# A change to a kernel

A Trainium2 kernel in raw Bass. Each change is traced through the code before it is run; then its result is given, and at the end why.

## The inputs

From the reference program:

~~~python
kernel_name = 'mk_dlrm_tower_d1_rec_r8_270b8a'
~~~

The reference program's inputs, by name, type and shape:

~~~text
dense_ctx: float32 [2048, 16]
ids: int32 [2048, 27]
tbl_0: float32 [12500, 128]
tbl_1: float32 [1250, 128]
tbl_2: float32 [1250, 128]
tbl_3: float32 [125000, 128]
tbl_4: float32 [1250, 128]
tbl_5: float32 [1000, 128]
tbl_6: float32 [12500, 128]
tbl_7: float32 [1250, 128]
tbl_8: float32 [1250, 128]
tbl_9: float32 [12500, 128]
tbl_10: float32 [1250, 128]
tbl_11: float32 [1000, 128]
tbl_12: float32 [12500, 128]
tbl_13: float32 [12500, 128]
tbl_14: float32 [1250, 128]
tbl_15: float32 [1000, 128]
tbl_16: float32 [12500, 128]
tbl_17: float32 [1000, 128]
tbl_18: float32 [1000, 128]
tbl_19: float32 [12500, 128]
tbl_20: float32 [1250, 128]
tbl_21: float32 [12500, 128]
tbl_22: float32 [1250, 128]
tbl_23: float32 [1250, 128]
tbl_24: float32 [1000, 128]
tbl_25: float32 [1000, 128]
tbl_26: float32 [1000, 128]
W_top1: float32 [367, 512]
b_top1: float32 [512]
W_top2: float32 [512, 256]
b_top2: float32 [256]
W_top3: float32 [256, 1]
~~~

## The kernel

This version passes the check below.

~~~python
import numpy as np
SAMPLES, DIM, FEATURES, DENSE = 2048, 128, 27, 16
TILE = 128
TILES = SAMPLES // TILE
UNIT_TILES = 2
UNIT = UNIT_TILES * TILE
UNITS = SAMPLES // UNIT
GROUPS, GROUP = 4, 32
HALF = GROUP // 2
PICKED_ROWS = {5: 1000, 11: 1000, 15: 1000, 17: 1000, 18: 1000, 24: 1000, 25: 1000, 26: 1000, 1: 1250, 2: 1250}
PICKED = list(PICKED_ROWS)
GATHERED = [f for f in range(FEATURES) if f not in PICKED]
NP, NG = len(PICKED), len(GATHERED)
ORDER = GATHERED + PICKED
CHUNKS = [-(-PICKED_ROWS[f] // 128) for f in PICKED]
FIRST = [sum(CHUNKS[:k]) for k in range(NP)]
ALL = sum(CHUNKS)
BUNCHES = 2
BUNCH = max(CHUNKS) // BUNCHES
PER_TILE = NP * BUNCHES // UNIT_TILES
EARLY = NP // 2 * BUNCHES
BEFORE_DOTS = 4
RING = 3
ID_SLOTS = 4
RAW = 4
SHIFTS = (FEATURES - 1) // 2
WRAPPED = FEATURES + SHIFTS
PARTS = 3
ANCHORS = FEATURES // PARTS
PAIRS = ANCHORS * SHIFTS
DENSE_IN = [11, 5, 0]
PART_ROWS = [PAIRS + d for d in DENSE_IN]
H1, H2 = 512, 256
H1C, H2C = H1 // 128, H2 // 128
MLP = H1C + H2C + 1
PER_BANK = 4
BANKFULS = [GATHERED[a:a + PER_BANK] for a in range(0, NG, PER_BANK)]
NB = len(BANKFULS)
TRIPS = [(2 * u, 2 * u + 2) for u in range(UNITS - 1)] + [(TILES - 2, TILES - 1), (TILES - 1, TILES)]
WHOLE = UNITS - 1
ZT_TILES = 4
def first_layer_rows():
    rows = []
    dense = FEATURES * (FEATURES - 1) // 2
    for part in range(PARTS):
        for i in range(part * ANCHORS, (part + 1) * ANCHORS):
            for k in range(1, SHIFTS + 1):
                a, b = sorted((ORDER[i], ORDER[(i + k) % FEATURES]))
                rows.append(b * (b - 1) // 2 + a)
        rows += range(dense, dense + DENSE_IN[part])
        dense += DENSE_IN[part]
        rows += [-1] * (128 - PART_ROWS[part])
    return np.array(rows)
def row_numbers():
    return np.concatenate([n * np.arange(128)[:, None] + np.arange(n)[None, :] for n in CHUNKS], axis=1)
def build(nc, ids, picked_ids, tables, picked_tables, denseT, w1, b1, w2, b2, w3, ident_in, row_of_in, zeros_in, out):
    from contextlib import ExitStack
    import concourse.bass as bass
    from concourse import mybir
    from concourse.alu_op_type import AluOpType as ALU
    F32, F32R, I32, U32 = mybir.dt.float32, mybir.dt.float32r, mybir.dt.int32, mybir.dt.uint32
    ACT = mybir.ActivationFunctionType
    ctx = ExitStack()
    with ctx:
        def sb(name, shape, dt=F32):
            return ctx.enter_context(nc.sbuf_tensor(name, shape, dt))
        def pb(name, banks=1):
            return ctx.enter_context(nc.psum_tensor(name, [128, 512] if banks == 1 else [128, banks, 512], F32))
        def sem(name):
            return ctx.enter_context(nc.semaphore(name))
        ident = sb("ident", [128, 128])
        row_of = sb("row_of", [128, ALL])
        index = sb("index", [128, TILES, FEATURES], I32)
        ids_of = sb("ids_of", [128, ID_SLOTS, UNIT], I32)
        rows = sb("rows", [128, 2, NG, DIM])
        hi = sb("hi", [128, ALL * DIM], F32R)
        lo = sb("lo", [128, ALL * DIM], F32R)
        onehot = sb("onehot", [128, RING, BUNCH, UNIT], F32R)
        pickedT = sb("pickedT", [128, 2, NP, UNIT])
        eT = sb("eT", [128, 2, TILE, FEATURES])
        pairs = sb("pairs", [128, WRAPPED, GROUP])
        packed = sb("packed", [128, FEATURES, SHIFTS])
        zT = sb("zT", [128, PARTS, ZT_TILES * TILE])
        w1s = sb("w1s", [128, PARTS, H1])
        w2s = sb("w2s", [128, H1C, H2])
        w3s = sb("w3s", [128, H2C])
        b1s = sb("b1s", [128, H1C])
        b2s = sb("b2s", [128, H2C])
        h1 = sb("h1", [128, H1C, UNIT])
        h2 = sb("h2", [128, H2C, UNIT])
        ys = sb("ys", [1, 2, UNIT])
        turned = [pb(f"turned{k}") for k in range(2)]
        dots = pb("dots", 2)
        pick = [pb(f"pick{k}") for k in range(2)]
        layer = pb("layer")
        zturn = pb("zturn")
        index_loaded = [sem("index_loaded_first"), sem("index_loaded_rest")]
        gathered = [[sem(f"gathered{k}_{j}") for j in range(NB)] for k in range(2)]
        ident_loaded, row_of_loaded = sem("ident_loaded"), sem("row_of_loaded")
        weights_loaded = sem("weights_loaded")
        table_loaded = [sem(f"table_loaded{k}") for k in range(NP)]
        ids_loaded = [sem(f"ids_loaded{k}") for k in range(ID_SLOTS)]
        hi_split, lo_split = sem("hi_split"), sem("lo_split")
        dots_cleared = sem("dots_cleared")
        turned_filled, turned_copied = sem("turned_filled"), sem("turned_copied")
        onehot_ready, onehot_used = sem("onehot_ready"), sem("onehot_used")
        pick_copied, picked_placed = sem("pick_copied"), sem("picked_placed")
        dots_filled, dots_regrouped = sem("dots_filled"), sem("dots_regrouped")
        pairs_packed = sem("pairs_packed")
        zturn_filled, zT_copied = sem("zturn_filled"), sem("zT_copied")
        dense_loaded = [sem(f"dense_loaded{k}") for k in range(2)]
        layer_filled, layer_copied = sem("layer_filled"), sem("layer_copied")
        y_stored, table_in = [sem(f"y_stored{k}") for k in range(2)], sem("table_in")
        raw_halves = [pickedT[:, 1, :, :].rearrange("p f b -> p (f b)"), eT[:, 1, :, :].rearrange("p b f -> p (b f)")]
        def raw_of(k):
            half, at = raw_halves[k % RAW // 2], k % 2 * max(CHUNKS) * DIM
            return half[:, at:at + CHUNKS[k] * DIM]
        def chunks_of(k):
            return slice(FIRST[k] * DIM, (FIRST[k] + CHUNKS[k]) * DIM)
        def bunch(i):
            u, k, part = i // (NP * BUNCHES), i // BUNCHES % NP, i % BUNCHES
            n = CHUNKS[k] // BUNCHES
            return u, k, range(FIRST[k] + part * n, FIRST[k] + (part + 1) * n)
        def trip_of_unit(u):
            return u if u < WHOLE else len(TRIPS) - 1
        def zT_columns(trip):
            t0, t1 = TRIPS[trip]
            return slice(t0 % ZT_TILES * TILE, (t0 % ZT_TILES + t1 - t0) * TILE)
        def layer_place(trip, m):
            t0, t1 = TRIPS[trip]
            bank = layer if trip < WHOLE else [layer, pick[0], pick[1]][(MLP * (trip - WHOLE) + m) % 3]
            return bank, (t1 - t0) * TILE
        BUNCHES_IN_ALL = UNITS * NP * BUNCHES
        block = ctx.enter_context(nc.Block())
        @block.gpsimd
        def _(pool):
            for n in range(TILES):
                if n < 2:
                    pool.wait_ge(index_loaded[n], 16)
                for a, f in enumerate(GATHERED):
                    if n >= 2 and a % PER_BANK == 0:
                        pool.wait_ge(turned_filled, NB * (n - 2) + a // PER_BANK + 1)
                    pool.indirect_dma_start(
                        rows[:, n % 2, a, :], None, tables[f],
                        bass.IndirectOffsetOnAxis(ap=index[:, n, f:f + 1].bitcast(U32), axis=0),
                    ).then_inc(gathered[n % 2][a // PER_BANK], 16)
        @block.sync
        def _(sp):
            by_tile = ids.rearrange("(n p) f -> p n f", p=TILE)
            def load_ids(i):
                u, k = i // NP, i % NP
                if i >= ID_SLOTS:
                    sp.wait_ge(onehot_ready, BUNCHES * (i - ID_SLOTS + 1))
                sp.dma_start(ids_of[:, i % ID_SLOTS, :],
                             picked_ids[k:k + 1, u * UNIT:(u + 1) * UNIT].partition_broadcast(128)
                             .rearrange("p o b -> p (o b)")).then_inc(ids_loaded[i % ID_SLOTS], 16)
            def load_dense(u):
                if u >= 2:
                    sp.wait_ge(layer_filled, MLP * (u - 2) + H1C)
                at = 0
                for part, d in enumerate(DENSE_IN):
                    if d:
                        sp.dma_start(zT[PAIRS:PAIRS + d, part, u % 2 * UNIT:(u % 2 + 1) * UNIT],
                                     denseT[at:at + d, u * UNIT:(u + 1) * UNIT]).then_inc(dense_loaded[u % 2], 16)
                        at += d
            def store_y(trip):
                t0, t1 = TRIPS[trip]
                sp.wait_ge(layer_copied, MLP * (trip + 1))
                sp.dma_start(out[t0 * TILE:t1 * TILE, :].rearrange("b o -> o b"),
                             ys[:, trip % 2, 0:(t1 - t0) * TILE]).then_inc(y_stored[trip % 2], 16)
            sp.dma_start(index[:, 0, :], by_tile[:, 0, :]).then_inc(index_loaded[0], 16)
            load_ids(0)
            sp.dma_start(raw_of(0), picked_tables[0]).then_inc(table_loaded[0], 16)
            sp.dma_start(index[:, 1:TILES, :], by_tile[:, 1:TILES, :]).then_inc(index_loaded[1], 16)
            for k in range(1, NP):
                if k < ID_SLOTS:
                    load_ids(k)
                elif k - 1 >= ID_SLOTS:
                    load_ids(k - 1)
                if k >= RAW:
                    sp.wait_ge(lo_split, k - RAW + 1)
                sp.dma_start(raw_of(k), picked_tables[k]).then_inc(table_loaded[k], 16)
            load_ids(NP - 1)
            sp.dma_start(w1s[:, :, :], w1.rearrange("(a r) n -> r a n", a=PARTS)).then_inc(weights_loaded, 16)
            sp.dma_start(w2s[:, :, :], w2.rearrange("(c p) n -> p c n", p=128)).then_inc(weights_loaded, 16)
            sp.dma_start(w3s[:, :], w3).then_inc(weights_loaded, 16)
            sp.dma_start(b1s[:, :], b1).then_inc(weights_loaded, 16)
            sp.dma_start(b2s[:, :], b2).then_inc(weights_loaded, 16)
            for part in range(1, PARTS):
                r = PART_ROWS[part]
                sp.dma_start(zT[r:128, part, :], zeros_in[0:128 - r, :]).then_inc(weights_loaded, 16)
            load_dense(0)
            load_dense(1)
            for u in range(1, UNITS):
                for k in range(NP):
                    load_ids(u * NP + k)
                    if k == NP // 2:
                        if u >= 2:
                            load_dense(u)
                        if u >= 3:
                            store_y(u - 3)
            for trip in range(UNITS - 3, len(TRIPS)):
                store_y(trip)
            for k in range(2):
                sp.wait_ge(y_stored[k], 16 * len(range(k, len(TRIPS), 2)))
        @block.scalar
        def _(act):
            act.dma_start(row_of[:, :], row_of_in).then_inc(row_of_loaded, 16)
            act.dma_start(ident[:, :], ident_in).then_inc(ident_loaded, 16)
            def split_high(k):
                act.wait_ge(table_loaded[k], 16)
                nc.scalar.copy(hi[:, chunks_of(k)], raw_of(k)).then_inc(hi_split, 1)
            def copy_turned(n, j):
                if j == 0 and n >= 2:
                    act.wait_ge(dots_filled, 2 * (n - 1))
                if j == 0 and n == 1:
                    act.wait_ge(lo_split, NP)
                act.wait_ge(turned_filled, NB * n + j + 1)
                a, fs = j * PER_BANK, len(BANKFULS[j])
                nc.scalar.copy(eT[:, n % 2, :, a:a + fs],
                               turned[(NB * n + j) % 2][:, 0:fs * TILE].rearrange("p (f b) -> p b f", f=fs))\
                  .then_inc(turned_copied, 1)
            picks_seen = [0]
            def copy_picks(count):
                for i in range(picks_seen[0], picks_seen[0] + count):
                    u, k, _ = bunch(i)
                    if i % BUNCHES == BUNCHES - 1:
                        if u >= 2 and k == 0:
                            act.wait_ge(picked_placed, UNIT_TILES * (u - 1))
                        act.wait_ge(onehot_used, i + 1)
                        nc.scalar.copy(pickedT[:, u % 2, k, :], pick[(u * NP + k) % 2][:, 0:UNIT])\
                          .then_inc(pick_copied, 1)
                picks_seen[0] += count
            def place_picked(n):
                u, t = n // UNIT_TILES, n % UNIT_TILES
                if n >= 2:
                    act.wait_ge(dots_filled, 2 * (n - 1))
                act.wait_ge(pick_copied, NP * (u + 1))
                nc.scalar.copy(eT[:, n % 2, :, NG:FEATURES],
                               pickedT[:, u % 2, :, t * TILE:(t + 1) * TILE].rearrange("p f b -> p b f"))\
                  .then_inc(picked_placed, 1)
            def pack(n):
                act.wait_ge(dots_regrouped, n + 1)
                if n >= 1:
                    act.wait_ge(zturn_filled, n)
                flat = pairs[:, :, :].rearrange("p j i -> p (j i)")
                by_anchor = bass.AP(flat.tensor, flat.offset + GROUP,
                                    [list(flat.ap[0]), [GROUP + 1, FEATURES], [GROUP, SHIFTS]])
                nc.scalar.copy(packed[:, :, :], by_anchor).then_inc(pairs_packed, 1)
            def copy_zT(n):
                act.wait_ge(zturn_filled, n + 1)
                if n >= ZT_TILES:
                    act.wait_ge(layer_filled, MLP * (n // UNIT_TILES - 2) + H1C)
                at = n % ZT_TILES * TILE
                nc.scalar.copy(zT[0:PAIRS, :, at:at + TILE],
                               zturn[0:PAIRS, 0:PARTS * TILE].rearrange("p (a b) -> p a b", a=PARTS))\
                  .then_inc(zT_copied, 1)
            def copy_layer(trip, m):
                act.wait_ge(layer_filled, MLP * trip + m + 1)
                bank, n = layer_place(trip, m)
                if m < H1C:
                    op = nc.scalar.activation(h1[:, m, 0:n], bank[:, 0:n], ACT.Relu, bias=b1s[:, m:m + 1])
                elif m < H1C + H2C:
                    op = nc.scalar.activation(h2[:, m - H1C, 0:n], bank[:, 0:n], ACT.Relu,
                                              bias=b2s[:, m - H1C:m - H1C + 1])
                else:
                    if trip >= 2:
                        act.wait_ge(y_stored[trip % 2], 16 * (trip // 2))
                    op = nc.scalar.copy(ys[:, trip % 2, 0:n], bank[0:1, 0:n])
                op.then_inc(layer_copied, 1)
            act.wait_ge(dots_cleared, 1)
            nc.scalar.copy(ys[:, 0, 0:1], dots[0:1, 0, 0:1]).then_inc(table_in, 1)
            for k in range(NP // 2):
                split_high(k)
                if k > 0:
                    copy_picks(BUNCHES)
            copy_picks(BUNCHES)
            split_high(NP // 2)
            split_high(NP // 2 + 1)
            for n in range(TILES - 1):
                u = n // 2 - 1
                copy_turned(n, 0)
                copy_picks(2)
                if n % 2 == 1 and u >= 0:
                    copy_layer(u, 1)
                elif u >= 1:
                    copy_layer(u - 1, 5)
                copy_turned(n, 1)
                if n == 0:
                    split_high(NP // 2 + 2)
                copy_picks(2)
                if n % 2 == 1 and u >= 0:
                    copy_layer(u, 2)
                elif u >= 1:
                    copy_layer(u - 1, 6)
                copy_turned(n, 2)
                if n == 0:
                    split_high(NP // 2 + 3)
                copy_picks(2)
                if n % 2 == 1 and u >= 0:
                    copy_layer(u, 3)
                copy_turned(n, 3)
                if n == 0:
                    split_high(NP // 2 + 4)
                else:
                    pack(n - 1)
                copy_picks(2)
                if n == 0:
                    act.wait_ge(weights_loaded, 16 * (PARTS + 4))
                else:
                    copy_zT(n - 1)
                if n % 2 == 1:
                    place_picked(n)
                    if u >= 0:
                        copy_layer(u, 4)
                copy_turned(n, 4)
                copy_picks(2)
                if n % 2 == 0:
                    place_picked(n)
                    if u >= 0:
                        copy_layer(u, 0)
            n, u = TILES - 1, WHOLE - 1
            copy_turned(n, 0)
            copy_layer(u, 1)
            copy_layer(u, 2)
            place_picked(n)
            copy_layer(u, 3)
            copy_layer(u, 4)
            copy_turned(n, 1)
            pack(n - 1)
            copy_zT(n - 1)
            for m in range(5, MLP):
                copy_layer(u, m)
            for m in range(H1C):
                copy_layer(WHOLE, m)
            copy_turned(n, 2)
            for m in range(H1C, MLP):
                copy_layer(WHOLE, m)
            copy_turned(n, 3)
            copy_turned(n, 4)
            pack(n)
            copy_zT(n)
            for m in range(MLP):
                copy_layer(WHOLE + 1, m)
        @block.vector
        def _(dve):
            nc.vector.memset(dots[:, :, :], 0.0).then_inc(dots_cleared, 1)
            dve.wait_ge(row_of_loaded, 16)
            def one_hots(i):
                u, k, chunks = bunch(i)
                n = len(chunks)
                at = u * NP + k
                if i % BUNCHES == 0:
                    dve.wait_ge(ids_loaded[at % ID_SLOTS], 16 * (at // ID_SLOTS + 1))
                if i >= RING:
                    dve.wait_ge(onehot_used, i - RING + 1)
                nc.vector.tensor_tensor(
                    onehot[:, i % RING, 0:n, :],
                    ids_of[:, at % ID_SLOTS, :].unsqueeze(1).to_broadcast([128, n, UNIT]),
                    row_of[:, chunks.start:chunks.stop].unsqueeze(2).to_broadcast([128, n, UNIT]),
                    ALU.is_equal).then_inc(onehot_ready, 1)
            def split_low(k):
                dve.wait_ge(hi_split, k + 1)
                part = chunks_of(k)
                nc.vector.tensor_tensor(lo[:, part], raw_of(k), hi[:, part].bitcast(F32),
                                        ALU.subtract).then_inc(lo_split, 1)
            def regroup(n):
                dve.wait_ge(dots_filled, 2 * (n + 1))
                if n >= 1:
                    dve.wait_ge(pairs_packed, n)
                by_pair = dots[:, :, 0:HALF * FEATURES].rearrange("p h (q j) -> p j h q", q=HALF)
                nc.vector.transpose(pairs[:, 0:FEATURES, :].rearrange("p j (h q) -> p j h q", h=2), by_pair)
                nc.vector.transpose(pairs[:, FEATURES:WRAPPED, :].rearrange("p j (h q) -> p j h q", h=2),
                                    by_pair[:, 0:SHIFTS, :, :]).then_inc(dots_regrouped, 1)
            for k in range(NP):
                for part in range(BUNCHES):
                    one_hots(k * BUNCHES + part)
                split_low(k)
            at = NP * BUNCHES
            for n in range(TILES):
                upto = min(EARLY + PER_TILE * (n + 1) + BEFORE_DOTS + RING - 1, BUNCHES_IN_ALL)
                while at < upto:
                    one_hots(at)
                    at += 1
                regroup(n)
        @block.tensor
        def _(pe):
            def turn_rows(n, j):
                pe.wait_ge(gathered[n % 2][j], 16 * len(BANKFULS[j]) * (n // 2 + 1))
                if NB * n + j >= 2:
                    pe.wait_ge(turned_copied, NB * n + j - 1)
                for c in range(len(BANKFULS[j])):
                    op = nc.tensor.transpose(turned[(NB * n + j) % 2][:, c * TILE:(c + 1) * TILE],
                                             rows[:, n % 2, j * PER_BANK + c, :], ident[:, :])
                op.then_inc(turned_filled, 1)
            picks_done = [0]
            def picks(count):
                for i in range(picks_done[0], picks_done[0] + count):
                    u, k, chunks = bunch(i)
                    at = u * NP + k
                    bank = pick[at % 2]
                    if i % BUNCHES == 0 and at >= 2:
                        pe.wait_ge(pick_copied, at - 1)
                    if u == 0 and i % BUNCHES == 0:
                        pe.wait_ge(lo_split, k + 1)
                    pe.wait_ge(onehot_ready, i + 1)
                    for c, chunk in enumerate(chunks):
                        part = slice(chunk * DIM, (chunk + 1) * DIM)
                        first = chunk == FIRST[k]
                        last = chunk == FIRST[k] + CHUNKS[k] - 1
                        nc.tensor.matmul(bank[:, 0:UNIT], hi[:, part], onehot[:, i % RING, c, :], start=first, stop=False)
                        op = nc.tensor.matmul(bank[:, 0:UNIT], lo[:, part], onehot[:, i % RING, c, :], start=False, stop=last)
                    op.then_inc(onehot_used, 1)
                picks_done[0] += count
            def dot_products(n, h):
                if h == 0:
                    pe.wait_ge(turned_copied, NB * (n + 1))
                    pe.wait_ge(picked_placed, n + 1)
                    if n == 0:
                        pe.wait_ge(dots_cleared, 1)
                    else:
                        pe.wait_ge(dots_regrouped, n)
                for q in range(HALF):
                    for g in range(GROUPS):
                        b = g * GROUP + h * HALF + q
                        op = nc.tensor.matmul(dots[g * 32:g * 32 + FEATURES, h, q * FEATURES:(q + 1) * FEATURES],
                                              eT[:, n % 2, b, :], eT[:, n % 2, b, :], start=True, stop=True,
                                              tile_position=(0, 32 * g))
                op.then_inc(dots_filled, 1)
            def turn_pairs(n):
                pe.wait_ge(pairs_packed, n + 1)
                if n >= 1:
                    pe.wait_ge(zT_copied, n)
                for part in range(PARTS):
                    src = packed[:, part * ANCHORS:(part + 1) * ANCHORS, :].rearrange("p i k -> p (i k)")
                    op = nc.tensor.transpose(zturn[0:PAIRS, part * TILE:(part + 1) * TILE], src, ident[:, :])
                op.then_inc(zturn_filled, 1)
            def dense_layer(trip, m):
                t0, t1 = TRIPS[trip]
                if m == 0:
                    pe.wait_ge(zT_copied, t1)
                    pe.wait_ge(dense_loaded[min(trip, WHOLE) % 2], 32 * (min(trip, WHOLE) // 2 + 1))
                bank, n = layer_place(trip, m)
                result = MLP * trip + m
                if trip < WHOLE:
                    if result > 0:
                        pe.wait_ge(layer_copied, result)
                else:
                    before = 0 if m < H1C else H1C if m < H1C + H2C else H1C + H2C
                    pe.wait_ge(layer_copied, max(MLP * trip + before, result - 2, MLP * WHOLE))
                    if result == MLP * WHOLE:
                        pe.wait_ge(pick_copied, UNITS * NP)
                cols = zT_columns(trip)
                if m < H1C:
                    terms = [(w1s[:, p, m * 128:(m + 1) * 128], zT[:, p, cols]) for p in range(PARTS)]
                elif m < H1C + H2C:
                    a = (m - H1C) * 128
                    terms = [(w2s[:, c, a:a + 128], h1[:, c, 0:n]) for c in range(H1C)]
                else:
                    terms = [(w3s[:, c:c + 1], h2[:, c, 0:n]) for c in range(H2C)]
                to = bank[0:128 if m < MLP - 1 else 1, 0:n]
                for i, (w, x) in enumerate(terms):
                    op = nc.tensor.matmul(to, w, x, start=i == 0, stop=i == len(terms) - 1)
                op.then_inc(layer_filled, 1)
            picks(EARLY)
            pe.wait_ge(ident_loaded, 16)
            for n in range(TILES - 1):
                u = n // 2 - 1
                turn_rows(n, 0)
                picks(2)
                if n % 2 == 1 and u >= 0:
                    dense_layer(u, 1)
                elif u >= 1:
                    dense_layer(u - 1, 5)
                turn_rows(n, 1)
                if n >= 1:
                    dot_products(n - 1, 0)
                picks(2)
                if n % 2 == 1 and u >= 0:
                    dense_layer(u, 2)
                elif u >= 1:
                    dense_layer(u - 1, 6)
                turn_rows(n, 2)
                if n >= 1:
                    dot_products(n - 1, 1)
                picks(2)
                if n % 2 == 1 and u >= 0:
                    dense_layer(u, 3)
                turn_rows(n, 3)
                picks(2)
                if n == 0:
                    pe.wait_ge(weights_loaded, 16 * (PARTS + 4))
                else:
                    turn_pairs(n - 1)
                if n % 2 == 1 and u >= 0:
                    dense_layer(u, 4)
                turn_rows(n, 4)
                picks(2)
                if n % 2 == 0 and u >= 0:
                    dense_layer(u, 0)
            n, u = TILES - 1, WHOLE - 1
            turn_rows(n, 0)
            dense_layer(u, 1)
            dense_layer(u, 2)
            dot_products(n - 1, 0)
            dot_products(n - 1, 1)
            dense_layer(u, 3)
            dense_layer(u, 4)
            turn_rows(n, 1)
            turn_pairs(n - 1)
            for m in range(5, MLP):
                dense_layer(u, m)
            for m in range(H1C):
                dense_layer(WHOLE, m)
            turn_rows(n, 2)
            for m in range(H1C, MLP):
                dense_layer(WHOLE, m)
            turn_rows(n, 3)
            turn_rows(n, 4)
            dot_products(n, 0)
            dot_products(n, 1)
            turn_pairs(n)
            for m in range(MLP):
                dense_layer(WHOLE + 1, m)
def kernel(**inputs):
    import concourse.bacc as bacc
    from concourse import mybir
    from concourse.bass_utils import run_bass_kernel_spmd
    nc = bacc.Bacc("TRN2", target_bir_lowering=False, num_devices=1)
    ids = np.ascontiguousarray(inputs["ids"])
    w1 = np.asarray(inputs["W_top1"])
    w1 = np.concatenate([w1, np.zeros((1, H1), w1.dtype)])
    arrays = {
        "ids": ids,
        "picked_ids": np.ascontiguousarray(ids.T[PICKED]),
        "denseT": np.ascontiguousarray(np.asarray(inputs["dense_ctx"]).T),
        "w1": np.ascontiguousarray(w1[first_layer_rows()]),
        "b1": np.ascontiguousarray(np.asarray(inputs["b_top1"]).reshape(H1C, 128).T),
        "w2": np.ascontiguousarray(inputs["W_top2"]),
        "b2": np.ascontiguousarray(np.asarray(inputs["b_top2"]).reshape(H2C, 128).T),
        "w3": np.ascontiguousarray(np.asarray(inputs["W_top3"]).reshape(H2C, 128).T),
        "ident_in": np.eye(128, dtype=np.float32),
        "row_of_in": row_numbers().astype(np.float32),
        "zeros_in": np.zeros((128 - PAIRS, ZT_TILES * TILE), np.float32),
    }
    for f in GATHERED:
        arrays[f"tbl_{f}"] = np.ascontiguousarray(inputs[f"tbl_{f}"])
    for f, n in zip(PICKED, CHUNKS):
        padded = np.zeros((128 * n, DIM), np.float32)
        padded[:PICKED_ROWS[f]] = np.asarray(inputs[f"tbl_{f}"])
        arrays[f"picked_{f}"] = padded.reshape(128, n * DIM)
    aps = {n: nc.dram_tensor(f"in_{n}", a.shape, mybir.dt.from_np(a.dtype), kind="ExternalInput").ap()
           for n, a in arrays.items()}
    tables = {f: aps.pop(f"tbl_{f}") for f in GATHERED}
    picked_tables = [aps.pop(f"picked_{f}") for f in PICKED]
    out = nc.dram_tensor("out_y", [SAMPLES, 1], mybir.dt.float32, kind="ExternalOutput").ap()
    build(nc, tables=tables, picked_tables=picked_tables, out=out, **aps)
    result = run_bass_kernel_spmd(nc, [{f"in_{n}": a for n, a in arrays.items()}], core_ids=[0])
    return result.results[0]["out_y"]
~~~

## The check

Each version is built for the chip and then run in the instruction-level simulator with its race detector on. The run must end, and the outputs must be finite and agree with the reference within bounds. A version can fail by a data race, a semaphore race, a deadlock, NaN or inf, wrong values, a read of memory that it has not written, or a refusal by the build. The simulator fills memory that was never written with NaN and refuses most reads of bytes that still belong to an earlier tile.

## Change 1, to the kernel above

~~~diff
--- before.py
+++ after.py
@@ -9,20 +9,29 @@
 HALF = GROUP // 2
 PICKED_ROWS = {5: 1000, 11: 1000, 15: 1000, 17: 1000, 18: 1000, 24: 1000, 25: 1000, 26: 1000, 1: 1250, 2: 1250}
 PICKED = list(PICKED_ROWS)
+LAST_IN = range(UNITS)
 GATHERED = [f for f in range(FEATURES) if f not in PICKED]
 NP, NG = len(PICKED), len(GATHERED)
-ORDER = GATHERED + PICKED
+ORDER = GATHERED + PICKED[::-1]
 CHUNKS = [-(-PICKED_ROWS[f] // 128) for f in PICKED]
 FIRST = [sum(CHUNKS[:k]) for k in range(NP)]
 ALL = sum(CHUNKS)
+PICKS = [(u, k) for u in range(UNITS) for k in range(NP) if k < NP - 1 or u in LAST_IN]
 BUNCHES = 2
 BUNCH = max(CHUNKS) // BUNCHES
-PER_TILE = NP * BUNCHES // UNIT_TILES
-EARLY = NP // 2 * BUNCHES
-BEFORE_DOTS = 4
+BUNCHES_IN_ALL = BUNCHES * len(PICKS)
+FIRST_PICK = [sum(1 for v, _ in PICKS if v < u) for u in range(UNITS + 1)]
 RING = 3
 ID_SLOTS = 4
 RAW = 4
+TURN_EARLY = 6
+def bunches_in(n):
+    u = n // UNIT_TILES + 1
+    if u >= UNITS:
+        return (0,) * 5
+    both = BUNCHES * (FIRST_PICK[u + 1] - FIRST_PICK[u])
+    mine = both // 2 if n % UNIT_TILES else both - both // 2
+    return tuple((mine + 4 - j) // 5 for j in range(5))
 SHIFTS = (FEATURES - 1) // 2
 WRAPPED = FEATURES + SHIFTS
 PARTS = 3
@@ -34,8 +43,13 @@
 H1C, H2C = H1 // 128, H2 // 128
 MLP = H1C + H2C + 1
 PER_BANK = 4
-BANKFULS = [GATHERED[a:a + PER_BANK] for a in range(0, NG, PER_BANK)]
-NB = len(BANKFULS)
+NB = -(-(NG + 1) // PER_BANK)
+def gathered_in(n):
+    return GATHERED if n // UNIT_TILES in LAST_IN else GATHERED + PICKED[-1:]
+def bank_of(n, j):
+    return j * PER_BANK, min(PER_BANK, len(gathered_in(n)) - j * PER_BANK)
+def gathers_until(n, j):
+    return sum(bank_of(m, j)[1] for m in range(n % 2, n + 1, 2))
 TRIPS = [(2 * u, 2 * u + 2) for u in range(UNITS - 1)] + [(TILES - 2, TILES - 1), (TILES - 1, TILES)]
 WHOLE = UNITS - 1
 ZT_TILES = 4
@@ -72,7 +86,7 @@
         row_of = sb("row_of", [128, ALL])
         index = sb("index", [128, TILES, FEATURES], I32)
         ids_of = sb("ids_of", [128, ID_SLOTS, UNIT], I32)
-        rows = sb("rows", [128, 2, NG, DIM])
+        rows = sb("rows", [128, 2, NG + 1, DIM])
         hi = sb("hi", [128, ALL * DIM], F32R)
         lo = sb("lo", [128, ALL * DIM], F32R)
         onehot = sb("onehot", [128, RING, BUNCH, UNIT], F32R)
@@ -93,10 +107,10 @@
         dots = pb("dots", 2)
         pick = [pb(f"pick{k}") for k in range(2)]
         layer = pb("layer")
-        zturn = pb("zturn")
+        numbers = pb("numbers")
         index_loaded = [sem("index_loaded_first"), sem("index_loaded_rest")]
         gathered = [[sem(f"gathered{k}_{j}") for j in range(NB)] for k in range(2)]
-        ident_loaded, row_of_loaded = sem("ident_loaded"), sem("row_of_loaded")
+        ident_loaded, row_of_loaded, numbers_ready = sem("ident_loaded"), sem("row_of_loaded"), sem("numbers_ready")
         weights_loaded = sem("weights_loaded")
         table_loaded = [sem(f"table_loaded{k}") for k in range(NP)]
         ids_loaded = [sem(f"ids_loaded{k}") for k in range(ID_SLOTS)]
@@ -110,7 +124,7 @@
         zturn_filled, zT_copied = sem("zturn_filled"), sem("zT_copied")
         dense_loaded = [sem(f"dense_loaded{k}") for k in range(2)]
         layer_filled, layer_copied = sem("layer_filled"), sem("layer_copied")
-        y_stored, table_in = [sem(f"y_stored{k}") for k in range(2)], sem("table_in")
+        y_stored = [sem(f"y_stored{k}") for k in range(2)]
         raw_halves = [pickedT[:, 1, :, :].rearrange("p f b -> p (f b)"), eT[:, 1, :, :].rearrange("p b f -> p (b f)")]
         def raw_of(k):
             half, at = raw_halves[k % RAW // 2], k % 2 * max(CHUNKS) * DIM
@@ -118,11 +132,9 @@
         def chunks_of(k):
             return slice(FIRST[k] * DIM, (FIRST[k] + CHUNKS[k]) * DIM)
         def bunch(i):
-            u, k, part = i // (NP * BUNCHES), i // BUNCHES % NP, i % BUNCHES
+            (u, k), part = PICKS[i // BUNCHES], i % BUNCHES
             n = CHUNKS[k] // BUNCHES
             return u, k, range(FIRST[k] + part * n, FIRST[k] + (part + 1) * n)
-        def trip_of_unit(u):
-            return u if u < WHOLE else len(TRIPS) - 1
         def zT_columns(trip):
             t0, t1 = TRIPS[trip]
             return slice(t0 % ZT_TILES * TILE, (t0 % ZT_TILES + t1 - t0) * TILE)
@@ -130,14 +142,17 @@
             t0, t1 = TRIPS[trip]
             bank = layer if trip < WHOLE else [layer, pick[0], pick[1]][(MLP * (trip - WHOLE) + m) % 3]
             return bank, (t1 - t0) * TILE
-        BUNCHES_IN_ALL = UNITS * NP * BUNCHES
+        def results_before(n):
+            if n == TILES - 1:
+                return MLP * (WHOLE + 1)
+            return max(0, MLP * ((n + 1) // 2 - 1) + (H1C - 1 if n % 2 == 0 else -1))
         block = ctx.enter_context(nc.Block())
         @block.gpsimd
         def _(pool):
             for n in range(TILES):
                 if n < 2:
                     pool.wait_ge(index_loaded[n], 16)
-                for a, f in enumerate(GATHERED):
+                for a, f in enumerate(gathered_in(n)):
                     if n >= 2 and a % PER_BANK == 0:
                         pool.wait_ge(turned_filled, NB * (n - 2) + a // PER_BANK + 1)
                     pool.indirect_dma_start(
@@ -148,7 +163,7 @@
         def _(sp):
             by_tile = ids.rearrange("(n p) f -> p n f", p=TILE)
             def load_ids(i):
-                u, k = i // NP, i % NP
+                u, k = PICKS[i]
                 if i >= ID_SLOTS:
                     sp.wait_ge(onehot_ready, BUNCHES * (i - ID_SLOTS + 1))
                 sp.dma_start(ids_of[:, i % ID_SLOTS, :],
@@ -175,7 +190,7 @@
             for k in range(1, NP):
                 if k < ID_SLOTS:
                     load_ids(k)
-                elif k - 1 >= ID_SLOTS:
+                elif k > ID_SLOTS:
                     load_ids(k - 1)
                 if k >= RAW:
                     sp.wait_ge(lo_split, k - RAW + 1)
@@ -191,14 +206,13 @@
                 sp.dma_start(zT[r:128, part, :], zeros_in[0:128 - r, :]).then_inc(weights_loaded, 16)
             load_dense(0)
             load_dense(1)
-            for u in range(1, UNITS):
-                for k in range(NP):
-                    load_ids(u * NP + k)
-                    if k == NP // 2:
-                        if u >= 2:
-                            load_dense(u)
-                        if u >= 3:
-                            store_y(u - 3)
+            for i in range(NP, len(PICKS)):
+                load_ids(i)
+                u, k = PICKS[i]
+                if k == NP // 2 and u >= 3:
+                    store_y(u - 3)
+                    load_dense(u - 1)
+            load_dense(UNITS - 1)
             for trip in range(UNITS - 3, len(TRIPS)):
                 store_y(trip)
             for k in range(2):
@@ -216,7 +230,7 @@
                 if j == 0 and n == 1:
                     act.wait_ge(lo_split, NP)
                 act.wait_ge(turned_filled, NB * n + j + 1)
-                a, fs = j * PER_BANK, len(BANKFULS[j])
+                a, fs = bank_of(n, j)
                 nc.scalar.copy(eT[:, n % 2, :, a:a + fs],
                                turned[(NB * n + j) % 2][:, 0:fs * TILE].rearrange("p (f b) -> p b f", f=fs))\
                   .then_inc(turned_copied, 1)
@@ -226,18 +240,20 @@
                     u, k, _ = bunch(i)
                     if i % BUNCHES == BUNCHES - 1:
                         if u >= 2 and k == 0:
-                            act.wait_ge(picked_placed, UNIT_TILES * (u - 1))
+                            act.wait_ge(picked_placed, 2 * UNIT_TILES * (u - 1))
                         act.wait_ge(onehot_used, i + 1)
-                        nc.scalar.copy(pickedT[:, u % 2, k, :], pick[(u * NP + k) % 2][:, 0:UNIT])\
+                        nc.scalar.copy(pickedT[:, u % 2, NP - 1 - k, :], pick[i // BUNCHES % 2][:, 0:UNIT])\
                           .then_inc(pick_copied, 1)
                 picks_seen[0] += count
-            def place_picked(n):
+            def place_picked(n, part):
                 u, t = n // UNIT_TILES, n % UNIT_TILES
-                if n >= 2:
+                if n >= 2 and part == 0:
                     act.wait_ge(dots_filled, 2 * (n - 1))
-                act.wait_ge(pick_copied, NP * (u + 1))
-                nc.scalar.copy(eT[:, n % 2, :, NG:FEATURES],
-                               pickedT[:, u % 2, :, t * TILE:(t + 1) * TILE].rearrange("p f b -> p b f"))\
+                if part == 0:
+                    act.wait_ge(pick_copied, FIRST_PICK[u + 1])
+                at, to = ((0 if u in LAST_IN else 1), NP // 2) if part == 0 else (NP // 2, NP)
+                nc.scalar.copy(eT[:, n % 2, :, NG + at:NG + to],
+                               pickedT[:, u % 2, at:to, t * TILE:(t + 1) * TILE].rearrange("p f b -> p b f"))\
                   .then_inc(picked_placed, 1)
             def pack(n):
                 act.wait_ge(dots_regrouped, n + 1)
@@ -250,10 +266,10 @@
             def copy_zT(n):
                 act.wait_ge(zturn_filled, n + 1)
                 if n >= ZT_TILES:
-                    act.wait_ge(layer_filled, MLP * (n // UNIT_TILES - 2) + H1C)
+                    act.wait_ge(layer_filled, MLP * (n // 2 - 2) + H1C)
                 at = n % ZT_TILES * TILE
                 nc.scalar.copy(zT[0:PAIRS, :, at:at + TILE],
-                               zturn[0:PAIRS, 0:PARTS * TILE].rearrange("p (a b) -> p a b", a=PARTS))\
+                               layer[0:PAIRS, 0:PARTS * TILE].rearrange("p (a b) -> p a b", a=PARTS))\
                   .then_inc(zT_copied, 1)
             def copy_layer(trip, m):
                 act.wait_ge(layer_filled, MLP * trip + m + 1)
@@ -268,69 +284,65 @@
                         act.wait_ge(y_stored[trip % 2], 16 * (trip // 2))
                     op = nc.scalar.copy(ys[:, trip % 2, 0:n], bank[0:1, 0:n])
                 op.then_inc(layer_copied, 1)
-            act.wait_ge(dots_cleared, 1)
-            nc.scalar.copy(ys[:, 0, 0:1], dots[0:1, 0, 0:1]).then_inc(table_in, 1)
-            for k in range(NP // 2):
-                split_high(k)
-                if k > 0:
-                    copy_picks(BUNCHES)
-            copy_picks(BUNCHES)
-            split_high(NP // 2)
-            split_high(NP // 2 + 1)
+            act.wait_ge(row_of_loaded, 16)
+            nc.scalar.copy(numbers[:, 0:ALL], row_of[:, :]).then_inc(numbers_ready, 1)
+            split_high(0)
+            split_high(1)
+            for k in range(FIRST_PICK[1]):
+                if k + 2 < NP:
+                    split_high(k + 2)
+                copy_picks(BUNCHES)
+                if k == TURN_EARLY:
+                    for j in range(NB):
+                        copy_turned(0, j)
+            if FIRST_PICK[1] < NP:
+                split_high(NP - 1) if FIRST_PICK[1] + 2 < NP else None
+            act.wait_ge(weights_loaded, 16 * (PARTS + 4))
+            place_picked(0, 0)
+            place_picked(0, 1)
             for n in range(TILES - 1):
-                u = n // 2 - 1
-                copy_turned(n, 0)
-                copy_picks(2)
-                if n % 2 == 1 and u >= 0:
-                    copy_layer(u, 1)
-                elif u >= 1:
-                    copy_layer(u - 1, 5)
-                copy_turned(n, 1)
-                if n == 0:
-                    split_high(NP // 2 + 2)
-                copy_picks(2)
-                if n % 2 == 1 and u >= 0:
+                u, b = n // 2 - 1, bunches_in(n)
+                if n > 0:
+                    copy_turned(n, 0)
+                copy_picks(b[0])
+                if u >= 0 and n % 2:
                     copy_layer(u, 2)
                 elif u >= 1:
                     copy_layer(u - 1, 6)
-                copy_turned(n, 2)
-                if n == 0:
-                    split_high(NP // 2 + 3)
-                copy_picks(2)
-                if n % 2 == 1 and u >= 0:
+                if n > 0:
+                    copy_turned(n, 1)
+                    place_picked(n, 0)
+                copy_picks(b[1])
+                if u >= 0 and n % 2:
                     copy_layer(u, 3)
-                copy_turned(n, 3)
-                if n == 0:
-                    split_high(NP // 2 + 4)
-                else:
+                if n > 0:
+                    copy_turned(n, 2)
+                    place_picked(n, 1)
+                copy_picks(b[2])
+                if n > 0:
+                    copy_turned(n, 3)
                     pack(n - 1)
-                copy_picks(2)
-                if n == 0:
-                    act.wait_ge(weights_loaded, 16 * (PARTS + 4))
-                else:
+                copy_picks(b[3])
+                if n > 0:
                     copy_zT(n - 1)
-                if n % 2 == 1:
-                    place_picked(n)
-                    if u >= 0:
-                        copy_layer(u, 4)
-                copy_turned(n, 4)
-                copy_picks(2)
-                if n % 2 == 0:
-                    place_picked(n)
-                    if u >= 0:
-                        copy_layer(u, 0)
+                if u >= 0:
+                    copy_layer(u, 4 if n % 2 else 0)
+                if n > 0:
+                    copy_turned(n, 4)
+                copy_picks(b[4])
+                if u >= 0:
+                    copy_layer(u, 5 if n % 2 else 1)
             n, u = TILES - 1, WHOLE - 1
             copy_turned(n, 0)
-            copy_layer(u, 1)
             copy_layer(u, 2)
-            place_picked(n)
             copy_layer(u, 3)
-            copy_layer(u, 4)
+            place_picked(n, 0)
+            place_picked(n, 1)
+            pack(n - 1)
+            for m in range(H1C, MLP):
+                copy_layer(u, m)
             copy_turned(n, 1)
-            pack(n - 1)
             copy_zT(n - 1)
-            for m in range(5, MLP):
-                copy_layer(u, m)
             for m in range(H1C):
                 copy_layer(WHOLE, m)
             copy_turned(n, 2)
@@ -345,11 +357,10 @@
         @block.vector
         def _(dve):
             nc.vector.memset(dots[:, :, :], 0.0).then_inc(dots_cleared, 1)
-            dve.wait_ge(row_of_loaded, 16)
+            dve.wait_ge(numbers_ready, 1)
             def one_hots(i):
                 u, k, chunks = bunch(i)
-                n = len(chunks)
-                at = u * NP + k
+                n, at = len(chunks), i // BUNCHES
                 if i % BUNCHES == 0:
                     dve.wait_ge(ids_loaded[at % ID_SLOTS], 16 * (at // ID_SLOTS + 1))
                 if i >= RING:
@@ -357,7 +368,7 @@
                 nc.vector.tensor_tensor(
                     onehot[:, i % RING, 0:n, :],
                     ids_of[:, at % ID_SLOTS, :].unsqueeze(1).to_broadcast([128, n, UNIT]),
-                    row_of[:, chunks.start:chunks.stop].unsqueeze(2).to_broadcast([128, n, UNIT]),
+                    numbers[:, chunks.start:chunks.stop].unsqueeze(2).to_broadcast([128, n, UNIT]),
                     ALU.is_equal).then_inc(onehot_ready, 1)
             def split_low(k):
                 dve.wait_ge(hi_split, k + 1)
@@ -372,24 +383,27 @@
                 nc.vector.transpose(pairs[:, 0:FEATURES, :].rearrange("p j (h q) -> p j h q", h=2), by_pair)
                 nc.vector.transpose(pairs[:, FEATURES:WRAPPED, :].rearrange("p j (h q) -> p j h q", h=2),
                                     by_pair[:, 0:SHIFTS, :, :]).then_inc(dots_regrouped, 1)
+            at = 0
             for k in range(NP):
-                for part in range(BUNCHES):
-                    one_hots(k * BUNCHES + part)
+                for part in range(BUNCHES if k < FIRST_PICK[1] else 0):
+                    one_hots(at)
+                    at += 1
                 split_low(k)
-            at = NP * BUNCHES
+            used = BUNCHES * FIRST_PICK[1]
             for n in range(TILES):
-                upto = min(EARLY + PER_TILE * (n + 1) + BEFORE_DOTS + RING - 1, BUNCHES_IN_ALL)
-                while at < upto:
+                used += sum(bunches_in(n))
+                more = sum(bunches_in(n + 1)[0:2]) if n + 1 < TILES else 0
+                while at < min(used + more + RING - 1, BUNCHES_IN_ALL):
                     one_hots(at)
                     at += 1
                 regroup(n)
         @block.tensor
         def _(pe):
             def turn_rows(n, j):
-                pe.wait_ge(gathered[n % 2][j], 16 * len(BANKFULS[j]) * (n // 2 + 1))
+                pe.wait_ge(gathered[n % 2][j], 16 * gathers_until(n, j))
                 if NB * n + j >= 2:
                     pe.wait_ge(turned_copied, NB * n + j - 1)
-                for c in range(len(BANKFULS[j])):
+                for c in range(bank_of(n, j)[1]):
                     op = nc.tensor.transpose(turned[(NB * n + j) % 2][:, c * TILE:(c + 1) * TILE],
                                              rows[:, n % 2, j * PER_BANK + c, :], ident[:, :])
                 op.then_inc(turned_filled, 1)
@@ -397,11 +411,11 @@
             def picks(count):
                 for i in range(picks_done[0], picks_done[0] + count):
                     u, k, chunks = bunch(i)
-                    at = u * NP + k
+                    at = i // BUNCHES
                     bank = pick[at % 2]
                     if i % BUNCHES == 0 and at >= 2:
                         pe.wait_ge(pick_copied, at - 1)
-                    if u == 0 and i % BUNCHES == 0:
+                    if u <= 1 and i % BUNCHES == 0:
                         pe.wait_ge(lo_split, k + 1)
                     pe.wait_ge(onehot_ready, i + 1)
                     for c, chunk in enumerate(chunks):
@@ -415,7 +429,7 @@
             def dot_products(n, h):
                 if h == 0:
                     pe.wait_ge(turned_copied, NB * (n + 1))
-                    pe.wait_ge(picked_placed, n + 1)
+                    pe.wait_ge(picked_placed, 2 * (n + 1))
                     if n == 0:
                         pe.wait_ge(dots_cleared, 1)
                     else:
@@ -431,9 +445,11 @@
                 pe.wait_ge(pairs_packed, n + 1)
                 if n >= 1:
                     pe.wait_ge(zT_copied, n)
+                if results_before(n) > 0:
+                    pe.wait_ge(layer_copied, results_before(n))
                 for part in range(PARTS):
                     src = packed[:, part * ANCHORS:(part + 1) * ANCHORS, :].rearrange("p i k -> p (i k)")
-                    op = nc.tensor.transpose(zturn[0:PAIRS, part * TILE:(part + 1) * TILE], src, ident[:, :])
+                    op = nc.tensor.transpose(layer[0:PAIRS, part * TILE:(part + 1) * TILE], src, ident[:, :])
                 op.then_inc(zturn_filled, 1)
             def dense_layer(trip, m):
                 t0, t1 = TRIPS[trip]
@@ -445,11 +461,13 @@
                 if trip < WHOLE:
                     if result > 0:
                         pe.wait_ge(layer_copied, result)
+                    if m == H1C:
+                        pe.wait_ge(zT_copied, t1 + 1)
                 else:
                     before = 0 if m < H1C else H1C if m < H1C + H2C else H1C + H2C
                     pe.wait_ge(layer_copied, max(MLP * trip + before, result - 2, MLP * WHOLE))
                     if result == MLP * WHOLE:
-                        pe.wait_ge(pick_copied, UNITS * NP)
+                        pe.wait_ge(pick_copied, len(PICKS))
                 cols = zT_columns(trip)
                 if m < H1C:
                     terms = [(w1s[:, p, m * 128:(m + 1) * 128], zT[:, p, cols]) for p in range(PARTS)]
@@ -462,54 +480,54 @@
                 for i, (w, x) in enumerate(terms):
                     op = nc.tensor.matmul(to, w, x, start=i == 0, stop=i == len(terms) - 1)
                 op.then_inc(layer_filled, 1)
-            picks(EARLY)
             pe.wait_ge(ident_loaded, 16)
+            for k in range(FIRST_PICK[1]):
+                picks(BUNCHES)
+                if k == TURN_EARLY:
+                    for j in range(NB):
+                        turn_rows(0, j)
+            pe.wait_ge(weights_loaded, 16 * (PARTS + 4))
             for n in range(TILES - 1):
-                u = n // 2 - 1
-                turn_rows(n, 0)
-                picks(2)
-                if n % 2 == 1 and u >= 0:
-                    dense_layer(u, 1)
-                elif u >= 1:
-                    dense_layer(u - 1, 5)
-                turn_rows(n, 1)
-                if n >= 1:
-                    dot_products(n - 1, 0)
-                picks(2)
-                if n % 2 == 1 and u >= 0:
+                u, b = n // 2 - 1, bunches_in(n)
+                if n > 0:
+                    turn_rows(n, 0)
+                picks(b[0])
+                if u >= 0 and n % 2:
                     dense_layer(u, 2)
                 elif u >= 1:
                     dense_layer(u - 1, 6)
-                turn_rows(n, 2)
-                if n >= 1:
+                if n > 0:
+                    dot_products(n - 1, 0)
+                    turn_rows(n, 1)
+                picks(b[1])
+                if u >= 0 and n % 2:
+                    dense_layer(u, 3)
+                if n > 0:
                     dot_products(n - 1, 1)
-                picks(2)
-                if n % 2 == 1 and u >= 0:
-                    dense_layer(u, 3)
-                turn_rows(n, 3)
-                picks(2)
-                if n == 0:
-                    pe.wait_ge(weights_loaded, 16 * (PARTS + 4))
-                else:
+                    turn_rows(n, 2)
+                picks(b[2])
+                if n > 0:
+                    turn_rows(n, 3)
+                picks(b[3])
+                if n > 0:
                     turn_pairs(n - 1)
-                if n % 2 == 1 and u >= 0:
-                    dense_layer(u, 4)
-                turn_rows(n, 4)
-                picks(2)
-                if n % 2 == 0 and u >= 0:
-                    dense_layer(u, 0)
+                if u >= 0:
+                    dense_layer(u, 4 if n % 2 else 0)
+                if n > 0:
+                    turn_rows(n, 4)
+                picks(b[4])
+                if u >= 0:
+                    dense_layer(u, 5 if n % 2 else 1)
             n, u = TILES - 1, WHOLE - 1
+            dot_products(n - 1, 0)
             turn_rows(n, 0)
-            dense_layer(u, 1)
             dense_layer(u, 2)
-            dot_products(n - 1, 0)
+            dense_layer(u, 3)
             dot_products(n - 1, 1)
-            dense_layer(u, 3)
-            dense_layer(u, 4)
+            for m in range(H1C, MLP):
+                dense_layer(u, m)
             turn_rows(n, 1)
             turn_pairs(n - 1)
-            for m in range(5, MLP):
-                dense_layer(u, m)
             for m in range(H1C):
                 dense_layer(WHOLE, m)
             turn_rows(n, 2)
~~~

### Trace

1. Diff in order.
 - `LAST_IN`, reversed `ORDER`, `PICKS`, `FIRST_PICK`, `bunches_in` replace the fixed pick counts.
 - `NB`, `gathered_in`, `bank_of`, `gathers_until` replace `BANKFULS`; `rows` grows to NG+1.
 - PSUM `zturn` becomes `numbers`; new semaphore `numbers_ready`; `table_in` goes.
 - `results_before` is new.
 - SP: ids follow `PICKS`, and `load_dense` moves.
 - ACT: `place_picked` is in two parts with doubled counts; `copy_zT` reads `layer`; the loop and tail are reordered.
 - DVE: `one_hots` reads `numbers`.
 - PE: `turn_pairs` writes `layer`; `dense_layer` gains `wait_ge(zT_copied, t1 + 1)` at `m == H1C`; the loop and tail are reordered.

2. Constants. `LAST_IN = range(8)`, so `PICKS` has 80 entries and `FIRST_PICK[u] = 10u`. For n=0..13, `both`=20 and `mine`=10, giving (14-j)//5 = 2 for each j. Then 20 early + 14*10 = 160 = `BUNCHES_IN_ALL`; n=14 gives zeros. NB = ceil(18/4) = 5; bank 4 holds 17-16 = 1 table. `gathers_until(n, j)` equals the old product. The counts agree.

3. Space. SBUF per partition: 512+336+1728+4096+18432+43008+43008+15360+20480+27648+5120+1404+6144+6144+4096+32+4096+2048+2048 = 205740 bytes, below about 212,800. PSUM: 2+2+2+1+1 = 8 banks. Both fit.

4. `numbers`: who writes it? ACT waits `row_of_loaded` 16, copies columns 0:84 as fp32 and increments `numbers_ready`; DVE waits for 1. The Trainium skill's PSUM page allows a VectorE instruction one PSUM tensor input; the other, `ids_of`, is in SBUF. No other instruction targets the bank. Closed by that wait.

5. Feature order. `copy_picks` writes slot NP-1-k, so slot s holds PICKED[9-s], the same as `ORDER[17+s]`. `place_picked` parts cover 0:5 and 5:10. Two increments per tile match PE's `2 * (n + 1)`. At u=2 the reuse wait is 4, meaning tiles 0 and 1 in both parts, already placed before ACT reaches n=2. Good.

6. Startup: can the table ring stall? ACT issues `split_high(k+2)` before copying pick k. Table k+2 needs `lo_split` at least k-1. For k=7, table 9 needs 6, and DVE's `split_low(5)` precedes everything PE needs for pick 7. SP's `load_ids(8)` waits ready 10 and `load_ids(9)` waits 12, both supplied. At k=6 PE turns tile 0 and ACT copies it at the same place in its order. `eT[:, 1]` is first overwritten at n=1, behind `lo_split` 10. `pickedT[:, 1]` is rewritten from bunch 21, whose one-hots follow `split_low(9)`. No stall.

7. Weights: five loads plus two zero fills = 112 = 16*(3+4). SP gets there after onehot_ready 12. SP at i=35 waits layer_copied 7, which PE and ACT reach at n=4, before unit 3's later ids are required. `load_dense(2)` then precedes dense_layer(2,0) at n=6. Closed.

8. The shared `layer` bank inside the loop. Even n=4 (u=1): PE has issued result (0,6), count 7; turn_pairs(3) waits `results_before(3)` = 7*1-1 = 6, one short. Can the transpose overwrite the unread result 6? It also waits `pairs_packed` 4, and ACT issues copy_layer(0,6) before pack(3). The Trainium skill's TensorE page calls ACT strict FIFO, so pack's completion covers that copy. At odd n=5 (u=1), `results_before(4)` = 10 against 11 issued; copy_layer(1,3) precedes pack(4). Also covered.

9. The new wait in `dense_layer` at m=4, in the loop. Trip 0 reaches it at n=3: t1=2, so `zT_copied` must reach 3. PE has just issued turn_pairs(2), and ACT runs copy_zT(2) before copy_layer(0,4). Satisfied. A middle trip, trip 3 at n=9: t1=8, the wait is for 9; turn_pairs(8) was just issued. Satisfied. Trip 5 at n=13 needs 13; turn_pairs(12) is issued in the same iteration. Satisfied.

10. The same wait in the tail, u = WHOLE-1 = 6. TRIPS[6] = (12, 14), so t1=14, and 6 < WHOLE=7 takes the branch. The loop is `for n in range(TILES - 1)`, n=0..14, and its last `turn_pairs(n - 1)` is turn_pairs(13). So `zturn_filled` is 14 and `zT_copied` can reach 14 at most. The PE tail is `dot_products(14,0)`, `turn_rows(15,0)`, layers (6,2), (6,3), `dot_products(14,1)`, then `for m in range(H1C, MLP): dense_layer(u, m)`. At m=4 it executes `pe.wait_ge(zT_copied, 15)`. Does another place supply the fifteenth increment? Only `copy_zT(14)`, which first waits `zturn_filled` 15, incremented by `turn_pairs(14)`. PE issues that after this very loop and after `turn_rows(n, 1)`. ACT in turn, having done pack(14), sits in copy_layer(6,4) waiting `layer_filled` 47, which dense_layer(6,4) would supply. PE waits for itself through ACT.

11. Another place in the tail: turn_pairs(14) would wait `results_before(14)` = 7*6+3 = 45 while 49 results were issued, and pack(14) precedes copy_layer(6,4..6) on ACT. The read of result (6,6) in `layer` would then be unordered against the transposes. PE never arrives there, because step 10's wait comes first.

12. Forecast. The numbering, memory and startup hold, and the loop's `layer` sharing is ordered. The tail stops on every schedule at `zT_copied` 15, with a maximum of 14. The possible bank race lies behind that stop, so a hang should be what is met first.

Verdict before the run: it deadlocks (chance of passing: 3 in 100).

### Result

The version deadlocked.

~~~text
DeadlockException: Deadlock detected!
simulate(): machine quiescent with 42 timeline(s) still parked — deadlock:
  core 0 I-1158: parked on SemWait { wait: SyncWait { sync_type: semaphore, id: 147, ant_name: Some("layer_copied"), wait_mode: sem_ge_imm, wait_value: Some(49), wait_reg: None }, receive_overhead_ns: 0 }
  core 0 I-1766: parked on SemWait { wait: SyncWait { sync_type: semaphore, id: 146, ant_name: Some("layer_filled"), wait_mode: sem_ge_imm, wait_value: Some(47), wait_reg: None }, receive_overhead_ns: 8 }
  core 0 I-2300: parked on SemWait { wait: SyncWait { sync_type: semaphore, id: 139, ant_name: Some("dots_filled"), wait_mode: sem_ge_imm, wait_value: Some(32), wait_reg: None }, receive_overhead_ns: 11 }
  core 0 I-6575: parked on SemWait { wait: SyncWait { sync_type: semaphore, id: 143, ant_name: Some("zT_copied"), wait_mode: sem_ge_imm, wait_value: Some(15), wait_reg: None }, receive_overhead_ns: 29 }
[cut]
~~~

## Trying a fix

Step 10 holds: `I-6575` waits for `zT_copied` 15 while `I-1766` waits for `layer_filled` 47. Trip 6 needs only 14 at `m == H1C`. The later transposes of tile 14, as step 11 warns, need `layer_copied` 49, not 45. This repair keeps the tail's order.

~~~diff
--- before.py
+++ after.py
@@ -144,6 +144,6 @@
             return bank, (t1 - t0) * TILE
         def results_before(n):
-            if n == TILES - 1:
-                return MLP * (WHOLE + 1)
+            if n >= TILES - 2:
+                return MLP * (WHOLE + n - (TILES - 2))
             return max(0, MLP * ((n + 1) // 2 - 1) + (H1C - 1 if n % 2 == 0 else -1))
         block = ctx.enter_context(nc.Block())
@@ -462,5 +462,5 @@
                     if result > 0:
                         pe.wait_ge(layer_copied, result)
-                    if m == H1C:
+                    if m == H1C and trip < WHOLE - 1:
                         pe.wait_ge(zT_copied, t1 + 1)
                 else:
~~~

Trip 6 already waited for `zT_copied` 14 at its first layer, so its remaining layers can run. `results_before` then gives 49 for tile 14 and 56 for tile 15. ACT copies all 49 results before `copy_turned(n, 1)`, so the new wait closes no cycle. Trip 7 starts only after `zT_copied` 15. No space is added. The remaining risk is a race in the loop or tail that the deadlock hid. Chance of passing: 88 in 100.

The patched version passed the check.

The run confirms that the tail now ends; the patched version was not run on a chip. The patch cures the fault and keeps the tail's order. The wait is dropped for trip 6 alone. The 49 in `results_before` orders the transposes after the last read, but no run tested that hunk alone. One place is left: `tables[f]` has no entry for `PICKED[-1]`, which matters once `LAST_IN` is shortened.

## Why change 1 failed

The rule comes from the code: an engine cannot pass a wait whose increment depends on its own later instruction. Before the change no layer waited for a later tile's transpose, since the transposes had a bank of their own, `zturn`, guarded by the copies out of it. Sharing `layer` makes each side wait for the other's last reader, in the order in which PE issues them. A chip would hang too; the Trainium skill's hang page names unsatisfiable semaphore waits as a cause.

The trace in hindsight. The forecast was right, and step 10 decided it. Step 11's second fault recounts correctly: only the last result, (6, 6), could be unread, since `dense_layer(6, 6)` itself waits for 48. The patched version orders that read by count. The race itself was never run, because the stop came before it. Step 8 rests the loop's `layer` sharing on ACT order; the patched version keeps those counts in the loop and passes the check.

To carry over. When a wait with a loop-shaped target such as `t1 + 1` goes into a helper that a reordered tail also calls, compute the target for the tail call. Then check that its last increment does not depend on an instruction issued later on the same engine.
